# A change to a kernel

A Trainium2 kernel in Tile. Each change is traced through the code before it is run; then its result is given, and at the end why.

## The kernel

This version passes the check below. Parts that the changes do not touch are left out, as marked.

~~~python
from collections import deque
from contextlib import ExitStack
import concourse.bass as bass
import concourse.tile as tile
from concourse import mybir
from concourse.masks import make_identity
from concourse._compat import with_exitstack
F32 = mybir.dt.float32
F32R = mybir.dt.float32r
I32 = mybir.dt.int32
AF = mybir.ActivationFunctionType
ALU = mybir.AluOpType
AX = mybir.AxisListType
PSUM = bass.MemoryType.PSUM
P = 128
C = 128
EPS = 1e-5
BLK = 512
NT = BLK // P
IMG = 64
DI = 64
NST = 16
DH = 32
NH = 4
NE = 8
ATT_SCALE = 1.0 / (128.0**0.5)
SCORE_MAX = 50.0
VALUE_MAX = 1e12
@with_exitstack
def conv_mamba_attn_moe_kernel(ctx: ExitStack, tc: tile.TileContext, t: dict):
    nc = tc.nc
    x, out = t["x"], t["out"]
    B, _, L = x.shape
    NB = L // BLK
    NTILE = L // P
    ROWS = BLK // IMG
    const = ctx.enter_context(tc.tile_pool(name="const", bufs=1))
    small = ctx.enter_context(tc.tile_pool(name="small", bufs=4))
    dram = ctx.enter_context(tc.tile_pool(name="dram", bufs=2, space=bass.MemoryType.DRAM))
    tsave = dram.tile([B, P, NTILE * C], F32, name="tsave", bufs=1)
    setup = ExitStack()
    scratch = setup.enter_context(tc.tile_pool(name="scratch", bufs=1))
    def load(name, shape=None, src=None, eng=nc.sync, pool=const):
        src = t[name] if src is None else src
        w = pool.tile(list(shape or src.shape), F32, name=f"w_{name}")
        eng.dma_start(out=w, in_=src)
        return w
    x0 = []
    for i in range(NB):
        xs = scratch.tile([P, BLK], F32, name=f"x0{i}")
        nc.sync.dma_start(out=xs, in_=x[0][:, i * BLK : (i + 1) * BLK])
        x0.append(xs)
    ident = const.tile([P, P], F32, name="ident")
    make_identity(nc, ident)
    ones = const.tile([1, P], F32, name="ones")
    nc.gpsimd.memset(ones, 1.0)
    mhalf = const.tile([P, NT], F32, name="mhalf")
    nc.gpsimd.memset(mhalf, -0.5)
    rev = const.tile([P, NE], F32, name="rev")
# ... lines 60 to 74 left out
    taps = const.tile([P, 9, P], F32, name="taps")
    for k in range(9):
        nc.vector.tensor_scalar_mul(taps[:, k, :], ident, fc1w[:, k : k + 1])
    inxc = const.tile([P, 2, P], F32, name="inxc")
# ... lines 79 to 81 left out
    amat = const.tile([P, NST], F32, name="amat")
    nc.scalar.activation(amat, alog, AF.Exp)
    nc.vector.tensor_scalar_mul(amat, amat, -1.0)
    wdt = const.tile([P, P], F32, name="wdt")
    crow = const.tile([P, C], F32, name="crow")
    general = const.tile([1, 1], I32, name="general")
    with tc.tile_pool(name="ps_w", bufs=2, space=PSUM) as ps_w:
        gst = small.tile([P, NB, 6], F32, name="gst", bufs=1)
        for i in range(NB):
            nc.vector.bn_stats(out=gst[:, i, :], in_=x0[i])
        gmv = small.tile([P, 2], F32, name="gmv", bufs=1)
        nc.vector.bn_aggr(out=gmv, in_=gst)
        pw = ps_w.tile([P, P], F32, name="pw")
        nc.tensor.matmul(pw[:, 0:1], lhsT=gmat, rhs=gmv[:, 0:1], start=True, stop=True)
        gm0 = small.tile([P, 1], F32, name="gm", bufs=2)
        nc.vector.tensor_copy(gm0, pw[:, 0:1])
        gd = small.tile([P, 1], F32, name="gd", bufs=1)
        nc.vector.tensor_sub(gd, gmv[:, 0:1], gm0)
        gv = small.tile([P, 1], F32, name="gv", bufs=1)
        nc.vector.scalar_tensor_tensor(gv, gd, gd, gmv[:, 1:2], ALU.mult, ALU.add)
        pw = ps_w.tile([P, P], F32, name="pw")
        nc.tensor.matmul(pw[:, 0:1], lhsT=gmat, rhs=gv, start=True, stop=True)
        gr0 = small.tile([P, 1], F32, name="gr", bufs=2)
        nc.vector.tensor_scalar_add(gr0, pw[:, 0:1], EPS)
        nc.gpsimd.tensor_tensor(gr0, gr0, mhalf[:, 0:1], ALU.pow)
        pw = ps_w.tile([P, P], F32, name="pw")
        nc.tensor.matmul(pw, lhsT=xdt, rhs=dtT, start=True, stop=True)
        nc.vector.tensor_copy(wdt, pw)
    setup.close()
    def any_scores(whole, tok):
        wq, wk, bq, bk, bv, bp = (load(k, pool=whole) for k in ("wq", "wk", "bq", "bk", "bv", "bp"))
        def normalised(src, psum):
            st = small.tile([P, NT, 6], F32, name="st")
            mv = small.tile([P, NT, 2], F32, name="mv")
# ... lines 116 to 119 left out
            rs = small.tile([P, NT], F32, name="rs")
            nc.gpsimd.tensor_scalar_add(rs, mv[:, :, 1], EPS)
            nc.gpsimd.tensor_tensor(rs, rs, mhalf, ALU.pow)
            xt = tok.tile([P, NT, C], F32, name="xt")
# ... lines 124 to 128 left out
        def transposed(src, psum):
            ps = psum.tile([P, BLK], F32, tag="work", name="ps_t")
            for j in range(NT):
                nc.tensor.transpose(ps[:, j * P : (j + 1) * P], src[:, j, :], ident)
            return ps
        def summed(ps, terms):
            for i, (lhsT, rhs) in enumerate(terms):
                nc.tensor.matmul(ps, lhsT=lhsT, rhs=rhs, start=i == 0, stop=i == len(terms) - 1)
        def experts(o, t_tok, xf, lg):
            if True:
                with (
                    tc.tile_pool(name="moe", bufs=2) as moe,
                    tc.tile_pool(name="ps_ex", bufs=2, space=PSUM) as ps_ex,
                    tc.tile_pool(name="ps_moe", bufs=2, space=PSUM) as psum,
                ):
                    wide = [P, NTILE, NE]
                    def routed(name, last=NE):
                        return moe.tile([P, NTILE, last], F32, name=name, bufs=1)
# ... lines 147 to 150 left out
                    nc.scalar.activation(pr, pr, AF.Exp)
                    nc.vector.tensor_reduce(m, pr, AX.X, ALU.add)
                    nc.vector.reciprocal(m, m)
                    nc.vector.tensor_mul(pr, pr, m.to_broadcast(wide))
                    revb = rev[:, None, :].to_broadcast(wide)
                    def largest(src, tag):
                        top, f, pick = routed(f"top{tag}", 1), routed(f"f{tag}", 1), routed(f"pick{tag}")
                        nc.vector.tensor_reduce(top, src, AX.X, ALU.max)
                        nc.vector.tensor_tensor(pick, src, top.to_broadcast(wide), ALU.is_equal)
                        nc.vector.tensor_mul(pick, pick, revb)
                        nc.vector.tensor_reduce(f, pick, AX.X, ALU.max)
                        nc.vector.tensor_tensor(pick, pick, f.to_broadcast(wide), ALU.is_equal)
                        return top, pick
                    top1, pick1 = largest(pr, 1)
                    rest = routed("rest")
                    nc.vector.scalar_tensor_tensor(rest, pick1, -2.0, pr, ALU.mult, ALU.add)
                    top2, pick2 = largest(rest, 2)
                    nc.vector.tensor_add(pick1, pick1, pick2)
# ... lines 169 to 173 left out
                    for i in range(NB):
                        for j in range(NT):
                            k = NT * i + j
                            ex = ps_ex.tile([P, NE, C], F32, name="ex")
                            exf = ex.rearrange("p e c -> p (e c)")
                            for u in range(2):
                                s = slice(u * BLK, (u + 1) * BLK)
                                nc.tensor.matmul(
                                    exf[:, s], lhsT=xf[:, k * P : (k + 1) * P], rhs=ewf[:, s],
                                    start=True, stop=True,
                                )
                            acc = t_tok[:, k, :]
                            for e in range(NE):
                                nc.vector.scalar_tensor_tensor(
                                    acc, ex[:, e, :], pr[:, k, e : e + 1], acc, ALU.mult, ALU.add
                                )
                        ps = psum.tile([P, BLK], F32, tag="work", name="ps_p")
# ... lines 191 to 194 left out
                        prT = moe.tile([NE, BLK], F32, name="prT")
                        nc.scalar.copy(prT, ps[0:NE, :])
                        ps = psum.tile([P, BLK], F32, tag="work", name="ps_f")
                        nc.tensor.matmul(ps, lhsT=eb8, rhs=prT, start=True, stop=False)
                        for j in range(NT):
                            nc.tensor.matmul(
                                ps[:, j * P : (j + 1) * P], lhsT=t_tok[:, NT * i + j, :], rhs=ident,
                                start=False, stop=j == NT - 1,
                            )
                        res = moe.tile([P, BLK], F32, name="res")
                        nc.scalar.copy(res, ps)
                        nc.sync.dma_start(out=o[:, i * BLK : (i + 1) * BLK], in_=res)
        def layer1_any(o, t_tok, xa):
            with ExitStack() as es:
                att = es.enter_context(tc.tile_pool(name="att", bufs=1))
                qT = [att.tile([P, L], F32, name=f"qT{hp}") for hp in range(2)]
                kT = [att.tile([P, L], F32, name=f"kT{hp}") for hp in range(2)]
                v = att.tile([P, NTILE, NH, 2 * DH], F32, name="v")
                nc.gpsimd.memset(v[:, :, :, DH:], 1.0)
                lg = att.tile([P, NTILE, NE], F32, name="lg")
                with tc.tile_pool(name="ps_qkv", bufs=4, space=PSUM) as psum:
                    for i in range(NB):
                        s = slice(i * BLK, (i + 1) * BLK)
                        for hp in range(2):
                            for dst, w, bias in ((qT, wq, bq), (kT, wk, bk)):
                                ps = psum.tile([P, BLK], F32, tag="work", name="ps_qk")
                                nc.tensor.matmul(ps, lhsT=w[:, hp, :], rhs=xa[:, s], start=True, stop=True)
                                nc.scalar.activation(
                                    dst[hp][:, s], ps, AF.Identity, bias=bias[:, hp : hp + 1]
                                )
                        ps = psum.tile([P, NT, NH, DH], F32, tag="work", name="ps_v")
# ... lines 226 to 231 left out
                xf = whole.tile([P, L], F32, tag="xcm", name="xf")
                with (
                    tc.tile_pool(name="sm", bufs=2) as sm,
                    tc.tile_pool(name="ps_sc", bufs=3, space=PSUM) as ps_sc,
                    tc.tile_pool(name="ps_av", bufs=1, space=PSUM) as ps_av,
                    tc.tile_pool(name="ps_att", bufs=1, space=PSUM) as psum,
                ):
                    def row_max(qb):
                        mx = sm.tile([P, NH, NT, NB], F32, name="mx")
                        for hp in range(2):
                            for j in range(NT):
                                k = NT * qb + j
                                for kb in range(NB):
                                    sc = ps_sc.tile([P, 2, BLK], F32, tag="sc", name="sc1")
                                    for u in range(2):
                                        r = slice(64 * u, 64 * u + DH)
                                        nc.tensor.matmul(
                                            sc[:, u, :], lhsT=qT[hp][r, k * P : (k + 1) * P],
                                            rhs=kT[hp][r, kb * BLK : (kb + 1) * BLK],
                                            start=True, stop=True,
                                        )
                                    nc.vector.tensor_reduce(
# ... lines 254 to 256 left out
                        neg = sm.tile([P, NH, NT], F32, name="neg")
                        nc.vector.tensor_reduce(neg, mx, AX.X, ALU.max, negate=True)
                        for h in range(NH):
                            r = 64 * (h % 2) + DH
                            ps = psum.tile([P, BLK], F32, tag="work", name="ps_m")
                            for j in range(NT):
                                nc.tensor.matmul(
                                    ps[r : r + 1, j * P : (j + 1) * P], lhsT=neg[:, h, j : j + 1],
                                    rhs=ident, start=True, stop=True,
                                )
                            nc.vector.tensor_copy(
                                qT[h // 2][r : r + 1, qb * BLK : (qb + 1) * BLK], ps[r : r + 1, :]
                            )
                    def attended(qb, sums):
                        s = slice(qb * BLK, (qb + 1) * BLK)
                        for hp in range(2):
                            av = ps_av.tile([P, BLK], F32, name="av")
                            for k in range(NTILE):
                                sc = ps_sc.tile([P, 2, BLK], F32, tag="sc", name="sc2")
                                for u in range(2):
                                    r = slice(64 * u, 64 * u + DH + 1)
                                    nc.tensor.matmul(
                                        sc[:, u, :], lhsT=kT[hp][r, k * P : (k + 1) * P],
                                        rhs=qT[hp][r, s], start=True, stop=True,
                                    )
                                pT = sm.tile([P, 2, BLK], F32, name="pT")
# ... lines 283 to 289 left out
                            avs = sm.tile([P, BLK], F32, name=f"avs{hp}")
                            nc.scalar.copy(avs, av)
                            sums.append(avs)
                    def closed(qb, sums):
                        ao = tok.tile([P, NT, NH, DH], F32, name="ao", bufs=1)
                        for j in range(NT):
                            ps = psum.tile([P, NH, 2 * DH], F32, tag="work", name="ps_a")
# ... lines 297 to 301 left out
                            rden = small.tile([P, NH, 1], F32, name="rden")
# ... lines 303 to 306 left out
                        aT = sm.tile([P, BLK], F32, name="aT", bufs=1)
                        nc.scalar.copy(aT, transposed(ao.rearrange("p j h d -> p j (h d)"), psum))
                        ps = psum.tile([P, NT, C], F32, tag="work", name="ps_o")
# ... lines 310 to 314 left out
                        ps = psum.tile([P, NT, NE], F32, tag="work", name="ps_r")
                        for j in range(NT):
                            k = NT * qb + j
                            nc.tensor.matmul(
                                ps[:, j, :], lhsT=xf[:, k * P : (k + 1) * P], rhs=rw,
                                start=True, stop=True,
                            )
                        nc.vector.tensor_add(
# ... lines 323 to 338 left out
    def queued(ins):
        e = ins.ins.engine
        if e in last:
            tc.add_manual_dep(
                ins.ins, last[e],
                mybir.DependencyInfo(mybir.DependencyClass.NoSync, mybir.DependencyReason.DATA),
                reason="order",
            )
        last[e] = ins.ins.name
        return ins
    class Queue:
        def __init__(self, engine):
            self.engine = engine
        def __getattr__(self, name):
            op = getattr(self.engine, name)
            return lambda *args, **kw: queued(op(*args, **kw))
    tensor, vector, scalar, gpsimd, sync = (
        Queue(e) for e in (nc.tensor, nc.vector, nc.scalar, nc.gpsimd, nc.sync)
    )
    def mm(out, lhsT, rhs, start=True, stop=True):
        tensor.matmul(out, lhsT=lhsT, rhs=rhs, start=start, stop=stop)
    def summed(ps, terms):
        for i, (lhsT, rhs) in enumerate(terms):
            mm(ps, lhsT, rhs, i == 0, i == len(terms) - 1)
    outgoing = []
    def send(out, in_, slots=1):
        outgoing.append([slots, out, in_])
    def flush():
        for entry in outgoing:
            entry[0] -= 1
            if entry[0] == 0:
                sync.dma_start(out=entry[1], in_=entry[2])
        outgoing[:] = [entry for entry in outgoing if entry[0]]
    main = ExitStack()
    def pool(name, bufs=1, space=None):
        return main.enter_context(
            tc.tile_pool(name=name, bufs=bufs, **({} if space is None else {"space": space}))
        )
# ... lines 377 to 379 left out
    def work(lane, shape=None):
        return ps_work.tile(shape or [P, BLK], F32, tag=f"work{lane}", name=f"ps_{lane}")
    def tmp(lane, name, shape=None):
        return side.tile(
            shape or [P, BLK], F32, tag=f"tmp{lane}", name=name, bufs=6 if lane == "X" else 4
        )
    def transposed(lane, src):
        ps = work(lane)
        for j in range(NT):
            tensor.transpose(ps[:, j * P : (j + 1) * P], src[:, j, :], ident)
        return ps
    def by_tile(src):
        return src.rearrange("p (j c) -> p j c", c=P)
    def moments(lane, src):
        st = small.tile([P, NT, 6], F32, name=f"st{lane}")
        mv = small.tile([P, NT, 2], F32, name=f"mv{lane}")
        for j in range(NT):
            vector.bn_stats(out=st[:, j, :], in_=src[:, j, :])
        for j in range(NT):
            vector.bn_aggr(out=mv[:, j, :], in_=st[:, j, :])
        rs = small.tile([P, NT], F32, name=f"rs{lane}")
        vector.tensor_scalar_add(rs, mv[:, :, 1], EPS)
        return mv, rs
    def spread(lane, src):
        mv, rs = moments(lane, src)
        gpsimd.tensor_tensor(rs, rs, mhalf, ALU.pow)
        return rs
    def normalised(lane, src):
        mv, rs = moments(lane, src)
        shift = small.tile([P, NT], F32, name=f"shift{lane}")
# ... lines 410 to 421 left out
        return xt
    held = set()
    group_of, y0_of, xn_of, pairs_of, in_of, gated, kqv = {}, {}, {}, {}, {}, {}, {}
    IMAGE = "p (r w) -> p r w"
    group_of[0] = gm0, gr0
    def load_x(src, i, name):
        xs = side.tile([P, BLK], F32, tag="xs", name=name, bufs=4)
        sync.dma_start(out=xs, in_=src[:, i * BLK : (i + 1) * BLK])
        return xs
    def group_norm(b):
        gst = small.tile([P, NB, 6], F32, name="gst", bufs=1)
# ... lines 433 to 443 left out
        gmv = small.tile([P, 2], F32, name="gmv", bufs=1)
# ... lines 445 to 448 left out
        gm = small.tile([P, 1], F32, name="gm", bufs=2)
        vector.tensor_copy(gm, ps[:, 0:1])
        gd = small.tile([P, 1], F32, name="gd", bufs=1)
        vector.tensor_sub(gd, gmv[:, 0:1], gm)
        gv = small.tile([P, 1], F32, name="gv", bufs=1)
        vector.scalar_tensor_tensor(gv, gd, gd, gmv[:, 1:2], ALU.mult, ALU.add)
        yield
        ps = work("Y")
        mm(ps[:, 0:1], gmat, gv)
        yield
        gr = small.tile([P, 1], F32, name="gr", bufs=2)
# ... lines 460 to 463 left out
    def first_norm(b, i, lane):
# ... lines 465 to 476 left out
        y0 = mix.tile([P, ROWS + 2, IMG + 2], F32, name="y0", bufs=4)
# ... lines 478 to 493 left out
    def y0_rows(b, i, dr=1, dc=1):
        return y0_of[b, i][:, dr : dr + ROWS, dc : dc + IMG]
    def conv(b, i):
        cm = tmp("Y", "cm")
        h = work("Y") if b == 0 else cm
        half = b == i == 0
        def tap(k):
            y0 = y0_rows(b, i, k // 3, k % 3)
            w = fc1w[:, k : k + 1]
            hr = (cm if half and k > 4 else h).rearrange(IMAGE, w=IMG)
            if b == 0 and not (half and k > 4):
                mm(hr, taps[:, k, :], y0, k == 0, k == (4 if half else 8))
            elif k == 0 or half and k == 5:
                vector.tensor_scalar(hr, y0, w, fc1b, ALU.mult, ALU.add)
            else:
                vector.scalar_tensor_tensor(hr, y0, w, hr, ALU.mult, ALU.add)
        for k in range(0, 5 if half else 9, 2):
            if b:
                yield
            tap(k)
            if k < (4 if half else 8):
                tap(k + 1)
            if half and k < 4:
                tap(k + 5)
                tap(k + 6)
            if b == 0:
                yield
                if half and k == 4:
                    vector.tensor_add(cm, h, cm)
                elif k == 8:
                    scalar.activation(cm, h, AF.Identity, bias=fc1b)
            yield
        ps = transposed("Y", by_tile(cm))
        yield
        xt = yield from normalised("Y", by_tile(ps))
# ... lines 529 to 537 left out
        vector.scalar_tensor_tensor(
            cm.rearrange(IMAGE, w=IMG), ps.rearrange(IMAGE, w=IMG), fc2b, y0_rows(b, i),
            ALU.add, ALU.add,
        )
        yield
        ps = transposed("Y", by_tile(cm))
        yield
        xt = yield from normalised("Y", by_tile(ps))
        ps = transposed("Y", xt)
        yield
        xn = mix.tile([P, 3 + BLK], F32, name="xn", bufs=3)
# ... lines 549 to 554 left out
        pairs = mix.tile([P, 2, 2 + BLK], F32, name="pairs")
# ... lines 556 to 565 left out
    def inputs(b, i, p):
        xn, pairs = xn_of[b, i], pairs_of[b, i]
        while held:
            yield
            yield
        held.add("in")
        ps = work("Y")
        summed(ps, [(inxc[:, j, :], pairs[:, p, 2 * j : 2 * j + BLK]) for j in range(2)])
# ... lines 574 to 576 left out
        xin = mix.tile([P, BLK], F32, name="xin", bufs=2)
        scalar.activation(xin, ps, AF.Silu, bias=cb)
        zs = mix.tile([P, BLK], F32, name="zs", bufs=4)
# ... lines 580 to 589 left out
        bcd = dram.tile([2, NST // 2, 2, 2 * BLK], F32, name="bcd", bufs=4)
# ... lines 591 to 596 left out
        delta = mix.tile([P, BLK], F32, name="delta", bufs=2)
# ... lines 598 to 600 left out
        du = mix.tile([P, BLK], F32, name="du", bufs=2)
        lost = du
        vector.tensor_scalar(lost, e, 1.0, -1.0, ALU.add, ALU.add)
        vector.tensor_sub(lost, e, lost)
        vector.tensor_add(ln, ln, lost)
        vector.tensor_add(delta, delta, ln)
        vector.tensor_mul(du, delta, xin)
        in_of[b, i, p] = xin, zs, delta, du, bcd
        done.add(("in", b, i, p))
        yield
    states = [mix.tile([P, 2, NST], F32, name=f"state{k}") for k in range(2)]
    decays = [mix.tile([P, 2, BLK + 1], F32, name=f"da{k}") for k in range(2)]
    for k in range(2):
        gpsimd.memset(decays[k][:, 0, BLK:], 0.0)
    def fetched(unit, k):
        b, i, p, n = unit
        w = mix.tile([P, 2, BLK], F32, name="rows", bufs=4)
        sync.dma_start(
            out=w.rearrange("p m q -> p (m q)"),
            in_=in_of[b, i, p][4][:, n // 2, k, :][None].to_broadcast([DI, 2, 2 * BLK]),
        )
        return w
    def decayed(unit, da, k):
        b, i, p, n = unit
        scalar.activation(
            da[:, k, 0:BLK], in_of[b, i, p][2], AF.Exp, scale=amat[:, n + k : n + k + 1]
        )
    def carried(unit):
        b, i, p, n = unit
        if (i, p, n) == (0, 0, 0):
            gpsimd.memset(states[b % 2], 0.0)
        h = mix.tile([P, 2, BLK + 1], F32, name="h", bufs=2)
        scalar.copy(h[:, 0, BLK:], states[b % 2][:, p, n + 1 : n + 2])
        return h
    def kept(unit, h):
        b, i, p, n = unit
        if i < NB - 1:
            scalar.copy(states[b % 2][:, p, n : n + 2], h[:, :, BLK - 1])
    def driven(unit, h, w):
        b, i, p, n = unit
        du = in_of[b, i, p][3]
        vector.tensor_mul(h[:, :, 0:BLK], w, du[:, None, :].to_broadcast([P, 2, BLK]))
    def scan(unit, h, da):
        b, i, p, n = unit
        h, da = (a.rearrange("p k q -> p (k q)")[:, 0 : 2 * BLK + 1] for a in (h, da))
        vector.tensor_tensor_scan(
            out=h, data0=da, data1=h, initial=states[b % 2][:, p, n : n + 1],
            op0=ALU.mult, op1=ALU.add,
        )
    def read(h, w):
        hc = mix.tile([P, 2, BLK], F32, name="hc", bufs=2)
        vector.tensor_mul(hc, w, h[:, :, 0:BLK])
        return hc
    def scanned(b, i, p, y):
        xin, zs, delta, du, bcd = in_of.pop((b, i, p))
        vector.scalar_tensor_tensor(xin, xin, dsk, y, ALU.mult, ALU.add)
        vector.tensor_mul(zs, xin, zs)
        gated[b, i, p] = zs
    def turned_on(y, term, first, last):
        for j in range(NT):
            s = slice(j * P, (j + 1) * P)
            tensor.matmul(
                y[:, s], lhsT=term[:, s], rhs=ident, start=first and j == 0,
                stop=last and j == NT - 1, is_transpose=True,
            )
    def summed_up(b, i, p, y):
        scanned(b, i, p, y)
        done.add(("scan", b, i, p))
        if p == 1:
            lanes["X"].appendleft((("closed", b, i), closed(b, i), []))
    def turned_back(b, i, p, yT):
        y = ps_y.tile([P, BLK], F32, name="y")
        for j in range(NT):
            tensor.transpose(y[:, j * P : (j + 1) * P], yT[:, j * P : (j + 1) * P], ident)
        return b, i, p, y
    vst = side.tile([P, NH, NT, 2 * DH], F32, name="vst")
    gpsimd.memset(vst[:, :, :, DH:], 1.0)
    def closed(b, i):
        if i == 0:
            kqv[b] = [], [], [], dram.tile([P, NTILE * C], F32, name="td", bufs=3)
        kd, qd, vd, td = kqv[b]
        j, u = divmod(i, 2)
        if u == 0:
            kd.append(dram.tile([P, 2, 2 * BLK], F32, name=f"kd{j}"))
            qd.append(dram.tile([P, 2, 2, 2 * BLK], F32, name=f"qd{j}"))
            vd.append(dram.tile([NH, 2, P, NT * 2 * DH], F32, name=f"vd{j}"))
# ... lines 687 to 689 left out
        vector.scalar_tensor_tensor(
            cm.rearrange(IMAGE, w=IMG), xn_of[b, i][:, 3:].rearrange(IMAGE, w=IMG), skip,
            y0_rows(b, i), ALU.mult, ALU.add,
        )
        xr = load_x(t["xtok"][b], i, "xr")
# ... lines 695 to 697 left out
        for p in range(2):
            r = slice(DI * p, DI * p + DI)
            mm(ps[r, :], wout[:, p, r], gated.pop((b, i, p)))
        done.add(("freed", b, i))
        yield
        vector.tensor_add(cm, ps, cm)
        vector.tensor_add(by_tile(xr), by_tile(xr), projb[:, None, :].to_broadcast([P, NT, C]))
        yield
        ps = transposed("X", by_tile(cm))
        yield
        rs = spread("X", by_tile(ps))
# ... lines 709 to 713 left out
        tt = side.tile([P, NT, C], F32, name="tt")
        for j in range(NT):
            vector.scalar_tensor_tensor(
                tt[:, j, :], ps[:, j, :], rs[:, j : j + 1], xr[:, j * P : (j + 1) * P],
                ALU.mult, ALU.add,
            )
        send(tsave[b][:, s], tt.rearrange("p j c -> p (j c)"), 2)
# ... lines 721 to 729 left out
        for d, w, bias in ((kd, wkn, bkn), (qd, wqn, bqn)):
# ... lines 731 to 733 left out
            hi, lo = tmp("X", "hi"), tmp("X", "lo")
            vector.tensor_scalar(hi.bitcast(F32R), ps, bias, None, ALU.add)
            vector.scalar_tensor_tensor(lo.bitcast(F32R), ps, bias, hi, ALU.add, ALU.subtract)
            for half, w in enumerate((hi, lo)):
                if len(d.shape) == 4:
                    send(d[:, :, half, sj], w[:, None, :].to_broadcast([P, 2, BLK]))
                else:
                    send(d[:, half, sj], w)
            yield
        ps = work("X", [P, NT, NH, DH])
# ... lines 744 to 749 left out
    STEP = 2
    LEAD = NST + 12
    def queries(b, qp, h):
        qs = att.tile([P, 2 * BLK], F32R, name="qs", bufs=2)
        src = kqv[b][1][qp][DH * h : DH * h + DH].rearrange("d a r l -> (d a r) l")
        sync.dma_start(out=qs.bitcast(F32), in_=src)
        return qs
    def keys(b, h, k, u, n):
        ks = att.tile([P, 2 * BLK], F32R, name="ks", bufs=3)
        src = kqv[b][0][k][DH * h : DH * h + DH].rearrange("d a l -> (d a) l")
        src = src[:, u * BLK : (u + n) * BLK]
        sync.dma_start(
            out=ks[:, : n * BLK].bitcast(F32),
            in_=src[:, None, :].to_broadcast([2 * DH, 2, n * BLK]),
        )
        return ks
    def values(b, h, k, u, n):
        v = att.tile([P, 2, NT, 2 * DH], F32, name="v", bufs=3)
        sync.dma_start(
            out=v[:, :n].rearrange("p i j d -> p i (j d)"),
            in_=kqv[b][2][k][h, u : u + n].rearrange("i p q -> p i q"),
        )
        return v
    RUNS = (
# ... lines 774 to 776 left out
    def ready(b, part):
        last = max(2 * part[0] + 1, 2 * part[2] + part[3] + part[4] - 1)
        return all(("closed", b, i) in done for i in range(last + 1))
    position = [None]
    def stocked(wanted):
        if position[0] is None:
            return True
        b, parts, at = position[0]
        if at == 0 and not ready(b, parts[0]):
            return True
        for part in parts[at:]:
            if not ready(b, part):
                return False
            wanted -= NT * part[4] // STEP
            if wanted <= 0:
                return True
        return True
    def attention(b):
        seen, parts = {}, []
# ... lines 796 to 803 left out
                        seen[q] == NB, None,
                    ))
        if b == B - 1:
            n = len(cuts) - 1
            ending = parts[-n:]
            assert not any(part[7] for part in ending)
            parts[-n:] = [(*part[:9], u) for u in range(2) for part in ending]
        assert all(n == NB for n in seen.values())
        def load(part, qs=None):
            q, h, k, u, n = part[:5]
            if qs is None:
                qs = queries(b, q, h)
            return qs, keys(b, h, k, u, n), values(b, h, k, u, n)
        prev = None
        ahead = None
        for at, part in enumerate(parts):
            q, h, k, _, n, first, last, more, final, only = part
            size = STEP if only is None else 2 * STEP
            position[0] = b, parts, at
            if ahead is None:
                while not ready(b, part):
                    yield None
                ahead = load(part)
                for _ in range(2):
                    yield None
            qs, ks, v = ahead
            ahead = None
            for g in range(0, NT * n, size):
                if g == 0 and last:
                    prev = None
                    if more:
                        prev = att.tile([P, BLK], F32, name="prev", bufs=2)
                        sync.dma_start(out=prev, in_=partial.pop((b, q, h)))
                if g >= NT * n - 4 * STEP and ahead is None and at + 1 < len(parts):
                    nxt = parts[at + 1]
                    if ready(b, nxt):
                        ahead = load(nxt, qs if nxt[:2] == (q, h) and not nxt[5] else None)
                scs = []
                for j in range(g, g + size, size // STEP):
                    sc = ps_sc.tile([P, 2, BLK], F32, name="sc")
                    pair = [(j, 0), (j, 1)] if only is None else [(j, only), (j + 1, only)]
                    for r, (i, u) in enumerate(pair):
                        mm(
                            sc[:, r, :], ks[:, i * P : (i + 1) * P],
                            qs[:, u * BLK : (u + 1) * BLK],
                        )
                    scs.append(([v[:, i // NT, i % NT, :] for i, _ in pair], sc))
                yield (
                    b, q, h, scs, first and g == 0, last and g + size == NT * n, prev, final,
                    only,
                )
    sums, partial, total, inverse, later = [None], {}, {}, {}, deque()
    def exponentials(group):
        pTs = []
        for v, sc in group[3]:
            pT = att.tile([P, 2, BLK], F32, name="pT", bufs=4)
            scalar.activation(pT, sc, AF.Exp, scale=ATT_SCALE)
            pTs.append((v, pT))
        return *group[:3], pTs, *group[4:]
    def weighted(group):
        b, q, h, pTs, first, last, prev, final, only = group
        if first:
            sums[0] = ps_av.tile([P, BLK], F32, name="av")
        av = sums[0]
        for k, (v, pT) in enumerate(pTs):
            for u in range(2):
                mm(
                    av[64 * u : 64 * u + 2 * DH, :], v[u], pT[:, u, :],
                    first and k == 0, last and k == STEP - 1,
                )
        if last:
            avs = att.tile([P, BLK], F32, name="avs", bufs=2)
            if prev is None:
                scalar.copy(avs, av)
            else:
                vector.tensor_add(avs, av, prev)
            if not final:
                partial[b, q, h] = dram.tile([P, BLK], F32, name=f"avd{q}{h}")
                send(partial[b, q, h], avs, 3)
                return
            if h == 0:
                total[b, q] = dram.tile([2, 2, NH, DH, BLK], F32, name=f"total{q}")
            if b == B - 1 and q == NB // 2 - 1:
                divided(b, q, h, avs, only)
                return
            d = total[b, q]
            send(d[:, :, h].rearrange("u k r q -> (u k) r q"), avs, 3)
            if h == NH - 1:
                work_left = inverted(b, q)
                later.extend((slot + n, work_left) for n in (4, 6, 8))
    quotient = []
    def divided(b, q, h, avs, only):
        if h == 0:
            quotient.extend(mix.tile([P, BLK], F32, name="xin", bufs=2) for _ in range(2))
        if only is not None:
            vector.tensor_add(avs[0 : 2 * DH, :], avs[0 : 2 * DH, :], avs[64 : 64 + 2 * DH, :])
        rec = att.tile([P, BLK], F32, name="prev", bufs=2)
        vector.reciprocal(rec, avs)
        for u in range(2) if only is None else (only,):
            r = 64 * u if only is None else 0
            vector.tensor_mul(
                quotient[u][DH * h : DH * h + DH, :], avs[r : r + DH, :],
                rec[r + DH : r + 2 * DH, :],
            )
            if h == NH - 1:
                lanes["X"].append((
                    ("out", b, 2 * q + u),
                    lambda lane, i=2 * q + u, a=quotient[u]: finished(b, i, lane, a), [],
                ))
    def inverted(b, q):
        den = small.tile([P, 2 * NH * BLK // P], F32, name="den", bufs=1)
        n = den.shape[1]
        for u in range(2):
            sync.dma_start(
                out=den[DI * u : DI * u + DI, :],
                in_=total[b, q][u, 1, :, 0].rearrange("h (a n) -> h a n", n=n),
            )
        yield
        vector.reciprocal(den, den)
        inverse[b, q] = d = dram.tile([2, NH, BLK], F32, name="inverse", bufs=4)
        send(d.rearrange("u h (a n) -> (u h a) n", n=n), den)
        yield
        for u in range(2):
            lanes["X"].append((
                ("out", b, 2 * q + u), lambda lane, i=2 * q + u: finished(b, i, lane), [],
            ))
        yield
    def finished(b, qb, lane, aT=None):
        q, u = divmod(qb, 2)
        td = kqv[b][3]
        s = slice(qb * BLK, (qb + 1) * BLK)
        acc = side.tile([P, NT, C], F32, name="acc", bufs=2)
        sync.dma_start(out=acc.rearrange("p j c -> p (j c)"), in_=td[:, s])
        if aT is None:
            aT, inv = tmp(lane, "aT"), tmp(lane, "inv")
            sync.dma_start(out=aT, in_=total[b, q][u, 0].rearrange("h d q -> (h d) q"))
            sync.dma_start(
                out=inv, in_=inverse[b, q][u][:, None, :].to_broadcast([NH, DH, BLK])
            )
            yield
            yield
            yield
            vector.tensor_mul(aT, aT, inv)
            yield
        ps = work(lane, [P, NT, C])
        for j in range(NT):
            mm(ps[:, j, :], aT[:, j * P : (j + 1) * P], wp)
        yield
        vector.tensor_add(acc, ps, acc)
        rs = spread(lane, acc)
        yield
        ps = transposed(lane, acc)
        yield
        xf = tmp(lane, "xf")
        scalar.copy(xf, ps)
        yield
        ps = work(lane, [P, NT, NE])
        for j in range(NT):
            mm(ps[:, j, :], xf[:, j * P : (j + 1) * P], rw)
        wide = [P, NT, NE]
        def routed(name, n=NE):
            return small.tile([P, NT, n], F32, name=f"{name}{lane}", bufs=1)
        yield
        both = routed("both", 2 * NE)
        pr = routed("pr")
        vector.tensor_mul(pr, ps, rs[:, :, None].to_broadcast(wide))
        vector.tensor_add(pr, pr, rb[:, None, :].to_broadcast(wide))
        m = routed("m", 1)
        vector.tensor_reduce(m, pr, AX.X, ALU.max)
        vector.tensor_sub(pr, pr, m.to_broadcast(wide))
        yield
        yield
        scalar.activation(pr, pr, AF.Exp)
        yield
        yield
        revb = rev[:, None, :].to_broadcast(wide)
        def largest(src, tag):
            top, f, pick = routed(f"top{tag}", 1), routed(f"f{tag}", 1), routed(f"pick{tag}")
            vector.tensor_reduce(top, src, AX.X, ALU.max)
            vector.tensor_tensor(pick, src, top.to_broadcast(wide), ALU.is_equal)
            vector.tensor_mul(pick, pick, revb)
            vector.tensor_reduce(f, pick, AX.X, ALU.max)
            vector.tensor_tensor(pick, pick, f.to_broadcast(wide), ALU.is_equal)
            return top, pick
        top1, pick1 = largest(pr, 1)
        rest = routed("rest")
        vector.scalar_tensor_tensor(rest, pick1, -2.0, pr, ALU.mult, ALU.add)
        top2, pick2 = largest(rest, 2)
        vector.tensor_add(pick1, pick1, pick2)
# ... lines 993 to 1004 left out
        shares = dram.tile([NE, BLK], F32, name=f"shares{lane}")
        send(shares, prT[NE:, :])
        yield
        def share(e):
            if lane == "X":
                w = side.tile([P, 2, BLK], F32, name="share", bufs=3)
            else:
                w = mix.tile([P, 2, BLK], F32, tag="rows", name="share", bufs=4)
            sync.dma_start(
                out=w.rearrange("p k q -> p (k q)"),
                in_=shares[e : e + 2].rearrange("e q -> (e q)")[None].to_broadcast([P, 2 * BLK]),
            )
            return w
        ps = work(lane)
        mm(ps, eb8, prT[0:NE, :], True, slot < END)
        yield
        one = slot >= END
# ... lines 1022 to 1052 left out
    def prepared_weights():
        kept_in = att.tile([P, 2, BLK], F32, name="pT", bufs=4).rearrange("p k q -> p (k q)")
        column = [0]
        def part(n, rows=P):
            c = column[0]
            column[0] += n
            return kept_in[0:rows, c : c + n]
        def bank():
            return ps_av.tile([P, BLK], F32, name="av")
# ... lines 1062 to 1091 left out
        vector.tensor_mul(gv, wv, wv)
        vector.tensor_reduce(sq[:, 2 * NH : 2 * NH + 1], gv, AX.X, ALU.add)
        yield
        vector.tensor_copy(g, ps[0:DH, 0 : 2 * NH * DH])
        vector.tensor_copy(crow, ps[:, 2 * NH * DH : 2 * NH * DH + C])
        vector.tensor_mul(g, g, g)
        vector.tensor_reduce(
            sq[0:DH, 0 : 2 * NH], g.rearrange("p (k d) -> p k d", d=DH), AX.X, ALU.add
        )
        yield
# ... lines 1102 to 1130 left out
        yield
        vector.scalar_tensor_tensor(most, wn, 1.001 * float(C) ** 0.5, bnorm, ALU.mult, ALU.add)
        vector.tensor_mul(score, most[:, 0:NH], most[:, NH:])
        vector.tensor_scalar(fine[:, 0:NH], score, SCORE_MAX / ATT_SCALE, None, ALU.is_le)
        vector.tensor_reduce(ok, fine, AX.X, ALU.min)
        vector.tensor_scalar(ok, ok, -1.0, 1.0, ALU.mult, ALU.add)
        vector.tensor_copy(general, ok)
        yield
    weights = prepared_weights()
    lanes, done, running = {"X": deque(), "Y": deque()}, set(), {}
    inside = {"X": False, "Y": False}
    def advance(lane, second):
        if inside[lane] != second:
            return False
        while True:
            if lane not in running:
                tasks = lanes[lane] if lanes[lane] or slot < END else lanes["X"]
                if tasks and lane == "Y" and tasks[0][0][0] == "closed":
                    return False
                if not tasks or not all(k in done for k in tasks[0][2]):
                    return False
                if (
                    tasks[0][0][0] == "out" and slot < END + 4
                    and not (2 <= slot % (2 * NST) < NST + 2 and stocked(LEAD))
                ):
                    return False
                key, stages, _ = tasks.popleft()
                running[lane] = key, stages(lane) if callable(stages) else stages
            key, stages = running[lane]
            try:
                next(stages)
                inside[lane] = not second
                return True
            except StopIteration:
                assert not second
                done.add(key)
                del running[lane]
    def until(key):
        while key not in done:
            flush()
            count = len(done)
            moved = [
                advance(*half) for half in (("X", True), ("Y", False), ("Y", True), ("X", False))
            ]
            assert any(moved) or len(done) > count, key
            if ("y0", *blocks[1]) in done:
                next(weights, None)
    blocks = [(b, i) for b in range(B) for i in range(NB)]
    def before(k, n):
        return [("freed", *blocks[k - n])] if k >= n else []
    X, Y = lanes["X"], lanes["Y"]
    def upper(k):
        b, i = blocks[k]
        if i == 0 and b > 0:
            Y.append((("group", b), group_norm(b), []))
        if k != 1:
            Y.append((("y0", b, i), first_norm(b, i, "Y"), before(k, 4)))
# ... lines 1188 to 1190 left out
            b, i = blocks[k]
            Y.append((("in", b, i, 1), inputs(b, i, 1), [("scan", *blocks[k - 1], 1)] if k else []))
        if k + 2 < len(blocks):
            b, i = blocks[k + 2]
            if k + 2 == 0 or i > 0:
                upper(k + 2)
        if 0 <= k + 1 < len(blocks):
            b, i = blocks[k + 1]
            below = [("y0", b, i + 1)] if i < NB - 1 else []
            Y.append((("xn", b, i), conv(b, i), before(k + 1, 3) + below))
            Y.append((
                ("in", b, i, 0), inputs(b, i, 0),
                before(k + 1, 2) + ([("scan", *blocks[k], 0)] if k >= 0 else []),
            ))
        if 0 < k + 2 < len(blocks) and blocks[k + 2][1] == 0:
            upper(k + 2)
    left = [None]
    def attention_groups():
        for b in range(B):
            yield from attention(b)
        left.clear()
    groups = attention_groups()
    units = [(b, i, p, n) for b, i in blocks for p in range(2) for n in range(0, NST, 2)]
    END = 2 * len(units)
    rows, due, closing, y_of = {}, deque(), deque(), {}
    h_of, slot = {}, 0
    def fetch(*wanted):
        for ahead, k in wanted:
            if ahead < len(units):
                until(("in", *units[ahead][:3]))
                rows[ahead, k] = fetched(units[ahead], k)
    def prepared(ahead, k):
        if ahead < len(units):
            decayed(units[ahead], decays[ahead % 2], k)
            if k:
                h_of[ahead] = carried(units[ahead])
    def ends(unit):
        return unit[3] == NST - 2
    waiting, summing = None, None
    while (
        slot < END or due or closing or summing or waiting or left or later or lanes["X"] or running
    ):
        at, odd = divmod(slot, 2)
        flush()
        if slot == 0:
            fetch((0, 0), (0, 1), (1, 0))
            for _ in weights:
                pass
            prepared(0, 0)
            prepared(0, 1)
        fetch((at + 2, 0) if odd else (at + 1, 1))
        unit = units[at] if at < len(units) else None
        prepared(at + 1, odd)
        if unit and not odd:
            h = h_of.pop(at)
            driven(unit, h, rows.pop((at, 0)))
        if summing:
            summed_up(*summing)
            summing = None
        advance("X", True)
        group = next(groups, None)
        if group:
            group = exponentials(group)
        if unit and not odd:
            scan(unit, h, decays[at % 2])
        if unit and odd:
            hc = read(h, rows.pop((at, 1)))
            late = 2 * (unit[3] == 0)
            due.append((slot + 1 + late, unit, 0, hc[:, 0, :], False))
            due.append((slot + 2, unit, 1, hc[:, 1, :], ends(unit)))
        advance("Y", False)
        while closing and closing[0][0] <= slot:
            summing = turned_back(*closing.popleft()[1:])
        while due and due[0][0] <= slot:
            _, (b, i, p, n), k, term, done_with = due.popleft()
            first = n == 0 and k == 0
            if first:
                y_of[b, i, p] = ps_y.tile([P, BLK], F32, name="y")
            turned_on(y_of[b, i, p], term, first, done_with)
            if done_with:
                yT = mix.tile([P, BLK], F32, name="yT")
                scalar.copy(yT, y_of.pop((b, i, p)))
                closing.append((slot + 1, b, i, p, yT))
        advance("Y", True)
        if unit and odd:
            kept(unit, h)
        if waiting:
            weighted(waiting)
        waiting = group
        advance("X", False)
        while later and later[0][0] <= slot:
            next(later.popleft()[1])
        slot += 1
    while outgoing:
        flush()
    main.close()
    with tc.If(nc.values_load(general[0:1, 0:1]) > 0):
        again = ExitStack()
        whole = again.enter_context(tc.tile_pool(name="whole", bufs=1))
        tok = again.enter_context(tc.tile_pool(name="tok", bufs=2))
        layer1_any, anew = any_scores(whole, tok)
        with tc.For_i(0, B, 1) as b:
            t_tok = whole.tile([P, NTILE, C], F32, name="t_tok")
            xa = whole.tile([P, L], F32, tag="xcm", name="xa")
            nc.sync.dma_start(
                out=t_tok.rearrange("p k c -> p (k c)"),
                in_=tsave[bass.ds(b, 1)].rearrange("o p q -> (o p) q"),
            )
            with tc.tile_pool(name="ps_again", bufs=4, space=PSUM) as psum:
                for i in range(NB):
                    ps = anew(t_tok[:, NT * i : NT * (i + 1), :], psum)
                    nc.scalar.copy(xa[:, i * BLK : (i + 1) * BLK], ps)
            layer1_any(out[bass.ds(b, 1)].rearrange("o p q -> (o p) q"), t_tok, xa)
        again.close()
def _laid_out(i):
    import numpy as np
    f = {k: np.asarray(a) for k, a in i.items()}
    c0 = {k[len("L0_conv_") :]: a for k, a in f.items() if k.startswith("L0_conv_")}
    def col(a):
        return a.reshape(-1, 1)
    def row(a):
        return a.reshape(1, -1)
    def twice(a):
        return np.repeat(a, 2, axis=0)
    z = np.zeros((P, P), np.float32)
    inx, inz = z.copy(), np.zeros((P, 2, P), np.float32)
    wout = np.zeros((P, 2, P), np.float32)
    wbc = np.zeros((P, 4, NST // 2, 2, 2), np.float32)
    xdt, dtT = np.zeros((4, P), np.float32), np.zeros((4, P), np.float32)
    for c in range(2):
        d = slice(c, P, 2)
        for p in range(2):
            s = slice(64 * p + 32 * c, 64 * p + 32 * c + 32)
            inx[s, d] = c0["in_proj_w"][:DI].T
            inz[s, p, d] = c0["in_proj_w"][DI:].T
            wout[d, p, s] = c0["out_proj_w"].T
        wbc[d, c] = c0["x_proj_w"][2:].reshape(2, NST // 2, 2, DI).transpose(3, 1, 0, 2)
        xdt[2 * c : 2 * c + 2, d] = c0["x_proj_w"][:2]
        dtT[2 * c : 2 * c + 2, d] = c0["dt_proj_w"].T
    w = f["L1_attn_W_qkv"].reshape(C, NH, DH, 3)
    bw = f["L1_attn_b_qkv"].reshape(NH, DH, 3)
    wq, wk = np.zeros((C, 2, P), np.float32), np.zeros((C, 2, P), np.float32)
    bq, bk = np.zeros((P, 2), np.float32), np.zeros((P, 2), np.float32)
    for h in range(NH):
        s = slice(64 * (h % 2), 64 * (h % 2) + DH)
        wq[:, h // 2, s], wk[:, h // 2, s] = w[:, h, :, 0], w[:, h, :, 1]
        bq[s, h // 2], bk[s, h // 2] = bw[h, :, 0], bw[h, :, 1]
        bk[64 * (h % 2) + DH, h // 2] = 1.0
    x = f["x"]
    laid = {
        "x": x.reshape(x.shape[0], C, -1),
        "xtok": x.reshape(x.shape[0], C, -1, P).transpose(0, 3, 2, 1).reshape(x.shape[0], P, -1),
        "gmat": np.kron(np.eye(C // 4), np.full((4, 4), 0.25)).astype(np.float32),
        "lnw": col(c0["ln_w"]), "lnb": col(c0["ln_b"]),
        "lcw": col(c0["lc_ln_w"]), "lcb": col(c0["lc_ln_b"]),
        "fc1w": c0["lc_fc1_w"].reshape(C, 9), "fc1b": col(c0["lc_fc1_b"]),
        "fc2T": c0["lc_fc2_w"].T, "fc2b": col(c0["lc_fc2_b"]),
        "inx": inx, "inz": inz,
        "cw": twice(c0["conv1d_w"]).T,
        "cb": col(twice(c0["conv1d_b"])),
        "xdt": xdt, "dtT": dtT, "dtb": col(twice(c0["dt_proj_b"])),
        "wbc": wbc.reshape(P, -1), "alog": twice(c0["A_log"]),
        "dsk": col(twice(c0["D_skip"])), "wout": wout,
        "projT": c0["proj_w"].T, "projb": row(c0["proj_b"]), "skip": c0["skip_scale"],
        "wq": wq, "wk": wk, "wv": w[:, :, :, 2].reshape(C, C),
        "bq": bq, "bk": bk, "bv": row(bw[:, :, 2]),
        "wqn": w[:, :, :, 0].reshape(C, C), "wkn": w[:, :, :, 1].reshape(C, C),
        "bqn": col(bw[:, :, 0]), "bkn": col(bw[:, :, 1]), "bvc": col(bw[:, :, 2]),
        "wp": f["L1_attn_W_proj"], "bp": row(f["L1_attn_b_proj"]),
        "rw": f["L1_ffn_router_w"], "rb": f["L1_ffn_router_b"],
        "ew": f["L1_ffn_expert_w"].transpose(1, 0, 2), "eb8": f["L1_ffn_expert_b"],
    }
    return {k: np.ascontiguousarray(a) for k, a in laid.items()}
def kernel(**inputs):
    import concourse.bacc as bacc
    from concourse.bass_utils import run_bass_kernel_spmd
    laid = _laid_out(inputs)
    nc = bacc.Bacc("TRN2", target_bir_lowering=False, num_devices=1)
    t = {
        k: nc.dram_tensor(f"in_{k}", a.shape, mybir.dt.from_np(a.dtype), kind="ExternalInput").ap()
        for k, a in laid.items()
    }
    t["out"] = nc.dram_tensor("out", laid["x"].shape, F32, kind="ExternalOutput").ap()
# ... lines 1374 to 1378 left out
~~~

## The check

Each version is built for the chip and then run in the instruction-level simulator with its race detector on. The run must end, and the outputs must be finite and agree with the reference within bounds. A version can fail by a data race, a semaphore race, a deadlock, NaN or inf, wrong values, a read of memory that it has not written, or a refusal by the build. The simulator fills memory that was never written with NaN and refuses most reads of bytes that still belong to an earlier tile. Tile gives a tile its slot at its first write; tiles of one tag take their slots in the order in which the code first writes them, while other ready work may be reordered; a deadlock over slots is found when the kernel is built.

## Change 1, to the kernel above

~~~diff
--- before.py
+++ after.py
@@ -891,11 +891,12 @@
             if h == NH - 1:
                 work_left = inverted(b, q)
                 later.extend((slot + n, work_left) for n in (4, 6, 8))
-    quotient = []
+    quotient, split = [], set()
     def divided(b, q, h, avs, only):
         if h == 0:
             quotient.extend(mix.tile([P, BLK], F32, name="xin", bufs=2) for _ in range(2))
         if only is not None:
+            split.add(only)
             vector.tensor_add(avs[0 : 2 * DH, :], avs[0 : 2 * DH, :], avs[64 : 64 + 2 * DH, :])
         rec = att.tile([P, BLK], F32, name="prev", bufs=2)
         vector.reciprocal(rec, avs)
@@ -1278,6 +1279,9 @@
             weighted(waiting)
         waiting = group
         advance("X", False)
+        if split == {0}:
+            for half in (("X", True), ("Y", False), ("Y", True), ("X", False)):
+                advance(*half)
         while later and later[0][0] <= slot:
             next(later.popleft()[1])
         slot += 1
~~~

### Trace

1. The hunks, in order.
   - Hunk 1: `quotient = []` becomes `quotient, split = [], set()`. This is a Python set and touches no memory.
   - Hunk 2: `split.add(only)` in `divided`, on the `only is not None` path. It emits no instruction.
   - Hunk 3: after the slot's last `advance("X", False)`, four more half-advances run while `split == {0}`. This touches whatever the lane generators emit: `work{lane}` banks, `tmp{lane}`, `small` tiles, DRAM `shares{lane}`, `share`/`rows`, and the order of emission against `flush()`.

2. Is `split` visible where it is read? `divided` and the main loop are in the same function and the set is mutated in place, so no rebinding occurs. `divided` first runs from `weighted`, after the assignment. This closes.

3. When is `split == {0}`? For `b == B - 1`, `parts[-n:] = [... for u in range(2) for part in ending]` runs all of u=0 and then all of u=1. `only` is 0 at the last group of the u=0 pass and 1 at the last group of the u=1 pass. With `size = 2 * STEP = 4`, a pass of NB blocks has NT*NB/4 = NB groups, one per slot. For a 64x64 image NB = 8, so the window is slots S to S+7. Loading ahead of the next part avoids idle slots.

4. Does the parity guard in `advance` stop the extra calls? `inside[lane] != second` only demands alternation. The main order is XT, YF, YT, XF and the extra order repeats it. After XF, `inside["X"]` is True, so the extra XT runs. Each lane therefore makes four steps per slot in place of two. The guard does not stop them.

5. What runs in the window? At S, `divided` with h == NH-1 appends `("out", b, 2*q)` to `lanes["X"]`. The `slot < END + 4` gate does not hold it once attention is past END+4. Lane Y can take such tasks too when its own deque is empty: `lanes[lane] if lanes[lane] or slot < END else lanes["X"]`.

6. Are direct data hazards made by doubling? On-chip tiles carry their dependencies from access to access, and `queued` adds only an edge to the instruction emitted before on that engine. Extra steps emit producers before consumers within one generator. Ordinary work banks and `tmp` tiles close here.

7. What relies on slots rather than on emission order? `send` only appends to `outgoing`. The DMA is emitted in `flush()`, which the main loop calls once, at the top of a slot. A reader emitted before that flush precedes its writer in program order, and no tracked dependency can order it after a write not yet emitted.

8. `finished` has such a pair: `send(shares, prT[NE:, :])`, `yield`, then the `eb8` matmul, `yield`, then `one = slot >= END` and the omitted lines that use `share(e)`. The reader is `in_=shares[e : e + 2]...`. Two steps separate the send from the earliest place for the reads. At two steps per slot, two steps always cross one flush: X send at XF, matmul at the next XT, read at that slot's XF; or Y send at YT, matmul at YF, read at YT. So the passing code has at least the distance it needs.

9. At four steps per slot, number a lane's steps after the flush 1 to 4. A send at step 1 or 2 has the earliest reading step at 3 or 4 of the same slot, before any flush.

10. Which step does the send get? With `aT` given, the stages are: 1 `acc` and matmul, 2 add and spread, 3 transpose, 4 `xf`, 5 router matmul, 6 scores, 7 idle, 8 Exp, 9 idle, 10 `largest`. Lines 993 to 1004 are omitted, so the count of yields there is not known. If stage 1 is the main XF of S, stage 4 is step 1 of S+1 and stage 12 is step 1 of S+3. If it begins at the extra XT or YF, stage 12 is step 2. Two omitted yields would put the send at stage 12, which is bad in every start. Three would put it at stage 13, which is bad for the first start and good for the others. Stage 12 is about slot S+3, well inside the window.

11. What does the early read see? `shares` is a fresh DRAM tile per task and its only printed writer is that `send`. The broadcast DMA would be emitted against a tile with no write, with the writer following as a later access.

12. Other deferred sends: `partial`, `total` and `inverse` are read through slot-counted `later` entries or through attention groups, one per slot. Their spacing in slots is unchanged. `td` for the last batch was sent during `closed`, long before. These close.

13. Weighing: no space or operand rule is touched. The fault that can be met is the `shares` read ahead of its deferred write. The uncertainty is the omitted yields and the exact place of the `share` calls. The forecast is a read of never-written DRAM memory.

Verdict before the run: it reads memory that it has not written, or goes out of bounds (chance of passing: 14 in 100).

### Result

The version produced NaN or inf.

~~~text
NonfiniteError: sharesX_41036 has 131072 nan elements, 100%
~~~

## Trying a fix

Steps 7 to 9 found it: `sharesX_41036` is lane X's `shares`, read before `flush()` emits its write. The 131072 NaN elements are one `share` broadcast, 128 × 2 × 512. Each extra round of half-advances needs its own `flush()` in front, as in `until`.

~~~diff
--- before.py
+++ after.py
@@ -1281,4 +1281,5 @@
         advance("X", False)
         if split == {0}:
+            flush()
             for half in (("X", True), ("Y", False), ("Y", True), ("X", False)):
                 advance(*half)
~~~

In the window every round of XT, YF, YT, XF now follows a `flush()`, so two steps of either lane cross one again, and the doubled stepping stays. Entries with counts 2 or 3 leave in fewer slots, but always after their producers were emitted, and their readers come no sooner than before. No tile is added. What remains is a slot-dependent choice or a `small` or PSUM reuse in the left-out lines of `finished`, which seems a modest risk. Chance of passing: 85 in 100.

The patched version passed the check.

The run confirms that a `flush()` before each extra round removes the NaN read; the patched version was not run on a chip. The patch cures the fault, since the write of `shares` is now emitted before its reads, and keeps the extra half-advances. It shortens the delay, in slots, of the sends that wait in the window, those with a count of 1 included. The sentence above that the readers "come no sooner than before" is too strong: a queued `finished` task can start sooner in the window and then reads `total` sooner. That is safe, because the last `later` entry appends the task only 8 slots after the last send of `total`, which `flush()` has emitted by then.

## Why change 1 failed

The deciding rule comes from the code: a deferred `send` is no write until `flush()` emits its DMA, and nothing makes an earlier-issued read wait for a later write. Two steps per lane between flushes protected these lines before the change. On a chip (not run) the load would fetch whatever old bytes that DRAM holds, giving wrong expert shares.

The trace in hindsight. Steps 7 to 9 and 11 decided it, and step 13's "read of never-written DRAM memory" surfaced as NaN from the fill.

Step 10 is false in "If it begins at the extra XT or YF, stage 12 is step 2": a lane starts only on a False half, so never at XT. Begun at the extra XF (step 4), stage 12 falls on step 3; only the extra YF start gives step 2. Hence "bad in every start" is false too: a send in step 3 is read at the earliest in step 1 of the next slot, after its flush.

Step 12's "Their spacing in slots is unchanged" does not hold for the reads of `total` and `inverse` in `finished`, which can come sooner when the lanes step faster. They close because the task is appended only after those sends have been flushed.

The two runs settle that a read on lane X was emitted before its send was flushed, and that a flush per round is enough. The left-out yields, the place of `share(e)`, and step 3's NB = 8 (L is not printed) remained assumptions.

To carry over. When a change makes generators advance more often per loop trip, count for each deferred write the steps up to its first read and check that the flush that emits it still falls between them on every starting phase.
